# A change to a kernel

A Trainium2 kernel in Tile for eight cores. Each change is traced through the code before it is run; then its result is given, and at the end why.

## The inputs

From the reference program:

~~~python
kernel_name = 'mk_prb_d1_jaxref_r4_0970cb'
_drawn_inputs = setup_float32
def setup_float32(seed: int=0):
    np.random.seed(seed)
    _w = jnp.asarray
    def _L0_attn_setup():
        import jax, jax.numpy as jnp
        import numpy as np
        B, L, D = (2, 512, 256)
        H, HD = (16, 64)
        LD = 64
        key = jax.random.key(0)
        ks = jax.random.split(key, 6)
        s = lambda fan_in: 1.0 / np.sqrt(fan_in)
        x_bld = jax.random.normal(ks[0], (B, L, D), dtype=jnp.float32)
        Wq = jax.random.normal(ks[1], (D, H, HD), dtype=jnp.float32) * s(D)
        Wkv_down = jax.random.normal(ks[2], (D, LD), dtype=jnp.float32) * s(D)
        Wk_up = jax.random.normal(ks[3], (LD, H, HD), dtype=jnp.float32) * s(LD)
        Wv_up = jax.random.normal(ks[4], (LD, H, HD), dtype=jnp.float32) * s(LD)
        Wout = jax.random.normal(ks[5], (H, HD, D), dtype=jnp.float32) * s(H * HD)
        return {'x_bld': x_bld, 'Wq': Wq, 'Wkv_down': Wkv_down, 'Wk_up': Wk_up, 'Wv_up': Wv_up, 'Wout': Wout}
    _L0_attn_in = _L0_attn_setup()
    def _L0_ffn_setup():
        import jax, jax.numpy as jnp
        import numpy as np
        D_MODEL = 256
        key = jax.random.key(0)
        k_x, k_w, k_a1, k_a2 = jax.random.split(key, 4)
        x = jax.random.normal(k_x, (4, 512, D_MODEL), dtype=jnp.float32)
        weight = jax.random.normal(k_w, (D_MODEL, D_MODEL), dtype=jnp.float32) * 0.02
        aux_weight1 = jax.random.normal(k_a1, (D_MODEL, D_MODEL), dtype=jnp.float32) * 0.02
        aux_weight2 = jax.random.normal(k_a2, (D_MODEL, D_MODEL), dtype=jnp.float32) * 0.02
        bias = jnp.zeros((D_MODEL,), dtype=jnp.float32)
        return {'x': x, 'weight': weight, 'aux_weight1': aux_weight1, 'aux_weight2': aux_weight2, 'bias': bias}
    _L0_ffn_in = _L0_ffn_setup()
    _d = {'L0_attn_x_bld': _L0_attn_in['x_bld'], 'L0_attn_Wq': _L0_attn_in['Wq'], 'L0_attn_Wkv_down': _L0_attn_in['Wkv_down'], 'L0_attn_Wk_up': _L0_attn_in['Wk_up'], 'L0_attn_Wv_up': _L0_attn_in['Wv_up'], 'L0_attn_Wout': _L0_attn_in['Wout'], 'L0_ffn_weight': _L0_ffn_in['weight'], 'L0_ffn_aux_weight1': _L0_ffn_in['aux_weight1'], 'L0_ffn_aux_weight2': _L0_ffn_in['aux_weight2'], 'L0_ffn_bias': _L0_ffn_in['bias']}
    _x0 = _d['L0_attn_x_bld']
    _d['L0_attn_x_bld'] = jax.random.normal(jax.random.fold_in(jax.random.key(0), 1), (8, 1024, 256), dtype=_x0.dtype)
    del _x0
    return _d
def setup_float32(seed=0):
    import zlib
    import numpy as np
    out = dict(_drawn_inputs(seed))
    spreads = {'L0_ffn_bias': (0.0, 0.1)}
    factors = {}
    for name, (base, spread) in spreads.items():
        noise = np.random.default_rng([zlib.crc32(name.encode()), seed]).standard_normal(out[name].shape)
        drawn = base * np.exp(spread * noise) if base else spread * noise
        out[name] = jnp.asarray(drawn.astype(out[name].dtype))
    for name, factor in factors.items():
        out[name] = (out[name] * factor).astype(out[name].dtype)
    return out
def setup_inputs():
    return {k: jnp.asarray(v).astype(jnp.bfloat16) for k, v in setup_float32(0).items()}
~~~

## The kernel

This version passes the check below.

~~~python
import concourse.tile as tile
from concourse import bass, mybir
from concourse.libnrt import PhysicalAddress
from concourse.replica_groups import get_dma_mask_from_physical, logical_to_physical_core_id
BF = mybir.dt.bfloat16
F32 = mybir.dt.float32
ACT = mybir.ActivationFunctionType
ALU = mybir.AluOpType
ET = mybir.EngineType
NC = 4
ORDER = (0, 3, 2, 1)
LAST = ORDER[-1]
def input_shard_spec():
    return {"L0_attn_x_bld": (("core_a", "core_b", "hbm"), None, None)}
def kernel(tc, ins, outs):
    nc = tc.nc
    x = ins["L0_attn_x_bld"]
    out = outs[0]
    with (
        tc.sbuf_pool(name="const", bufs=1) as cp,
        tc.sbuf_pool(name="work", bufs=2) as wp,
        tc.sbuf_pool(name="pp", bufs=8) as pp,
        tc.psum_pool(name="ps", bufs=2) as sps,
        tc.psum_pool(name="po", bufs=2) as ops,
        tc.psum_pool(name="pm", bufs=2) as mps,
    ):
        recv = cp.tile([128, 8, 8, 256], BF, name="recv")
        with tc.collective(replica_groups=[list(range(8))], shared_outs=[recv[:]], sems=NC + 1) as cc:
            with tc.manual_schedule(engines={ET.PE, ET.Activation, ET.DVE, ET.Pool}):
                body(tc, nc, cc, ins, x, out, recv, cp, wp, pp, sps, ops, mps)
def body(tc, nc, cc, ins, x, out, recv, cp, wp, pp, sps, ops, mps):
    warm = cp.tile([128, 512], BF, name="warm")
    nc.vector.memset(warm[:], 0.0)
    x_sb = cp.tile([128, 8, 256], BF, name="x_sb")
    xr = x[0].rearrange("(t p) d -> p t d", p=128)
    kv_sb = cp.tile([128, 1024], BF, name="kv_sb")
    wq_sb = cp.tile([128, 2, 1024], BF, name="wq_sb")
    wqr = ins["L0_attn_Wq"].rearrange("(c p) h k -> p c (h k)", p=128)
    wd_sb = cp.tile([128, 2, 2, 64], BF, name="wd_sb")
    wdr = ins["L0_attn_Wkv_down"].rearrange("(c p) l -> p c l", p=128)
    wo_sb = cp.tile([128, 8, 256], BF, name="wo_sb")
    w1_sb = cp.tile([128, 2, 256], BF, name="w1_sb")
    w2_sb = cp.tile([128, 2, 256], BF, name="w2_sb")
    w3_sb = cp.tile([128, 2, 256], BF, name="w3_sb")
    bias_sb = cp.tile([128, 256], BF, name="bias_sb")
    ident = cp.tile([128, 128], BF, name="ident")
    nc.sync.dma_start(out=x_sb[:, 0:2, :], in_=xr[:, 0:2, :])
    nc.scalar.dma_start(out=kv_sb[0:64, :], in_=ins["L0_attn_Wk_up"].rearrange("c h k -> c (h k)"))
    nc.sync.dma_start(out=wq_sb[:, :, 0:512], in_=wqr[:, :, 0:512])
    nc.scalar.dma_start(out=kv_sb[64:128, :], in_=ins["L0_attn_Wv_up"].rearrange("c h k -> c (h k)"))
    nc.sync.dma_start(out=x_sb[:, 2:4, :], in_=xr[:, 2:4, :])
    nc.scalar.dma_start(out=wd_sb[:, :, 0, :], in_=wdr)
    nc.sync.dma_start(out=wq_sb[:, :, 512:1024], in_=wqr[:, :, 512:1024])
    nc.sync.dma_start(out=x_sb[:, 4:6, :], in_=xr[:, 4:6, :])
    nc.sync.dma_start(out=x_sb[:, 6:8, :], in_=xr[:, 6:8, :])
    nc.sync.dma_start(out=wo_sb[:], in_=ins["L0_attn_Wout"].rearrange("(j s) k o -> (s k) j o", s=2))
    nc.sync.dma_start(out=w1_sb[:], in_=ins["L0_ffn_weight"].rearrange("(c p) o -> p c o", p=128))
    nc.sync.dma_start(out=w2_sb[:], in_=ins["L0_ffn_aux_weight1"].rearrange("(c p) o -> p c o", p=128))
    nc.sync.dma_start(out=w3_sb[:], in_=ins["L0_ffn_aux_weight2"].rearrange("(c p) o -> p c o", p=128))
    nc.sync.dma_start(out=bias_sb[:], in_=ins["L0_ffn_bias"][None, :].to_broadcast([128, 256]))
    nhalf = cp.tile([128, 2], F32, name="nhalf")
    nc.gpsimd.memset(nhalf[:], -0.5)
    nc.gpsimd.memset(ident[:], 1.0)
    nc.gpsimd.affine_select(out=ident[:], in_=ident[:], pattern=[[-1, 128]], compare_op=ALU.is_equal,
                            fill=0.0, base=0, channel_multiplier=1)
    wkbd = cp.tile([128, 8, 128], BF, name="wkbd")
    wvbd = cp.tile([128, 8, 128], BF, name="wvbd")
    nc.vector.memset(wkbd[:], 0.0)
    nc.vector.memset(wvbd[:], 0.0)
    lat_aug = cp.tile([128, 8, 65], BF, name="lat_aug")
    nc.vector.memset(lat_aug[:, :, 64:65], 1.0)
    flip = [0]
    def stage(shape, dt):
        flip[0] += 1
        if flip[0] % 2:
            return mps.tile(shape, dt, name="m")
        return ops.tile(shape, dt, name="o")
    def misc(shape, dt):
        return mps.tile(shape, dt, name="m")
    st = cp.tile([128, 8, 6], F32, name="st")
    mv = cp.tile([128, 8, 2], F32, name="mv")
    rstd = cp.tile([128, 8, 1], F32, name="rstd")
    xn = cp.tile([128, 8, 256], BF, name="xn")
    xnT = cp.tile([128, 2, 1024], BF, name="xnT")
    def ln_stats(i):
        for t in (2 * i, 2 * i + 1):
            nc.vector.bn_stats(out=st[:, t, :], in_=x_sb[:, t, :])
            nc.vector.bn_aggr(out=mv[:, t, :], in_=st[:, t, :])
        t2 = slice(2 * i, 2 * i + 2)
        nc.gpsimd.tensor_scalar_add(rstd[:, t2, :], mv[:, t2, 1:2], 1e-5)
        nc.gpsimd.tensor_tensor(out=rstd[:, t2, :], in0=rstd[:, t2, :], in1=nhalf[:, :, None], op=ALU.pow)
    def ln_norm(i, eng):
        for t in (2 * i, 2 * i + 1):
            eng.tensor_scalar(out=xn[:, t, :], in0=x_sb[:, t, :], scalar1=mv[:, t, 0:1],
                              scalar2=rstd[:, t, :], op0=ALU.subtract, op1=ALU.mult)
    def evac(eng, out_, in_):
        if eng == "A":
            nc.scalar.copy(out=out_, in_=in_)
        else:
            nc.vector.tensor_copy(out=out_, in_=in_)
    def xn_t(i, alloc, eng):
        pt = alloc([128, 2, 2, 128], BF)
        for c in range(2):
            for k in range(2):
                nc.tensor.transpose(pt[:, c, k, :], xn[:, 2 * i + k, c * 128:(c + 1) * 128], ident[:])
        evac(eng, xnT[:, :, i * 256:(i + 1) * 256], pt[:].rearrange("p c k q -> p c (k q)"))
    wqT = cp.tile([128, 8, 2, 128], BF, name="wqT")
    wqk = cp.tile([128, 2, 8, 128], BF, name="wqk")
    wvo = cp.tile([128, 8, 256], BF, name="wvo")
    w12T = cp.tile([128, 2, 256], BF, name="w12T")
    w1T = cp.tile([128, 2, 256], BF, name="w1T")
    wf = cp.tile([128, 2, 256], BF, name="wf")
    xf = cp.tile([128, 8, 256], F32, name="xf")
    def kv_t(dst, col, js, alloc, engs):
        pt = alloc([128, 4, 128], BF)
        for i, j in enumerate(js):
            nc.tensor.transpose(pt[:, i, :], kv_sb[:, j * 128:(j + 1) * 128], ident[:])
        for s in range(2):
            h = slice(s * 64, s * 64 + 64)
            evac(engs[s], dst[h, js[0]:js[-1] + 1, h], pt[h, :, col:col + 64])
    def wq_t(jj, alloc, eng):
        pt = alloc([128, 2, 2, 128], BF)
        for k in range(2):
            for c in range(2):
                nc.tensor.transpose(pt[:, k, c, :], wq_sb[:, c, (2 * jj + k) * 128:(2 * jj + k + 1) * 128], ident[:])
        evac(eng, wqT[:, 2 * jj:2 * jj + 2].rearrange("p a b c -> p (a b c)"), pt[:].rearrange("p a b c -> p (a b c)"))
    def wqk_mm(half, c, alloc, eng):
        pw = alloc([128, 4, 128], F32)
        for i in range(4):
            j = 4 * half + i
            nc.tensor.matmul(pw[:, i, :], lhsT=wqT[:, j, c, :], rhs=wkbd[:, j, :], start=True, stop=True)
        evac(eng, wqk[:, c, 4 * half:4 * half + 4, :], pw[:])
    latT = cp.tile([128, 1024], BF, name="latT")
    def lat(i, alloc, engs):
        pl = alloc([128, 384], F32)
        q = slice(i * 256, i * 256 + 256)
        for c in range(2):
            nc.tensor.matmul(pl[:, 0:256], lhsT=wd_sb[:, c, :, :].rearrange("p a l -> p (a l)"),
                             rhs=xnT[:, c, q], start=(c == 0), stop=(c == 1))
        for k in range(2):
            t = 2 * i + k
            for c in range(2):
                nc.tensor.matmul(pl[:, 256 + 64 * k:320 + 64 * k], lhsT=xnT[:, c, t * 128:(t + 1) * 128],
                                 rhs=wd_sb[:, c, 0, :], start=(c == 0), stop=(c == 1))
        evac(engs[0], latT[:, q], pl[:, 0:256])
        evac(engs[1], lat_aug[:, 2 * i:2 * i + 2, 0:64], pl[:, 256:384].rearrange("p (a b) -> p a b", a=2))
    def wvo_mm(i, eng="D"):
        pw = misc([128, 2, 256], F32)
        for k in range(2):
            nc.tensor.matmul(pw[:, k, :], lhsT=wvbd[:, 2 * i + k, :], rhs=wo_sb[:, 2 * i + k, :], start=True, stop=True)
        evac(eng, wvo[:, 2 * i:2 * i + 2], pw[:])
    def w1_t():
        pt = misc([128, 2, 2, 128], BF)
        for c in range(2):
            for k in range(2):
                nc.tensor.transpose(pt[:, k, c, :], w1_sb[:, c, k * 128:(k + 1) * 128], ident[:])
        nc.vector.tensor_copy(out=w1T[:].rearrange("p a b -> p (a b)"), in_=pt[:].rearrange("p a b c -> p (a b c)"))
    def wf_mm(dst, lh, rh):
        pw = misc([128, 2, 256], F32)
        for m in range(2):
            for c in range(2):
                nc.tensor.matmul(pw[:, m, :], lhsT=lh[:, c, m * 128:(m + 1) * 128], rhs=rh[:, c, :],
                                 start=(c == 0), stop=(c == 1))
        nc.vector.tensor_copy(out=dst[:], in_=pw[:])
    hbs = {}
    def ffn_a(i):
        pf = misc([128, 2, 256], F32)
        for k in range(2):
            for c in range(2):
                t = 2 * i + k
                nc.tensor.matmul(pf[:, k, :], lhsT=xnT[:, c, t * 128:(t + 1) * 128], rhs=wf[:, c, :],
                                 start=(c == 0), stop=(c == 1))
        hbs[i] = wp.tile([128, 2, 256], F32, name="hb")
        nc.vector.tensor_add(hbs[i][:], pf[:], bias_sb[:, None, :].to_broadcast([128, 2, 256]))
    def ffn_b(i):
        nc.scalar.activation(out=hbs[i][:], in_=hbs[i][:], func=ACT.Tanh)
        nc.gpsimd.tensor_add(xf[:, 2 * i:2 * i + 2, :], hbs[i][:], x_sb[:, 2 * i:2 * i + 2, :])
    qT = cp.tile([128, NC, 8, 256], BF, name="qT")
    def qproj(c, j, eng="D", alloc=misc):
        pq = alloc([128, 256], F32)
        for k in range(2):
            nc.tensor.matmul(pq[:], lhsT=wqk[:, k, j, :], rhs=xnT[:, k, c * 256:(c + 1) * 256],
                             start=(k == 0), stop=(k == 1))
        evac(eng, qT[:, c, j, :], pq[:])
    rall = cp.tile([128, NC, 8, 2, 2], F32, name="rall")
    outt = cp.tile([128, NC, 2, 256], BF, name="outt")
    ons = {c: cp.tile([128, 2, 8, 128], BF, name=f"on{c}") for c in range(NC)}
    oTs = {c: cp.tile([128, 8, 256], BF, name=f"oT{c}") for c in range(NC)}
    def y_half(c, qb):
        py = misc([128, 256], F32)
        for j in range(8):
            nc.tensor.matmul(py[:], lhsT=oTs[c][:, j, qb * 128:(qb + 1) * 128], rhs=wvo[:, j, :],
                             start=(j == 0), stop=(j == 7))
        nc.vector.tensor_add(outt[:, c, qb], py[:], xf[:, 2 * c + qb, :])
    def send(ci, c, tt):
        lo, hi = tt[0] - 2 * c, tt[-1] - 2 * c + 1
        for arm in tc.SwitchCoreId([ET.Pool, ET.SP], n=128):
            me = arm.logical % 8
            base = arm.logical - me
            dst = logical_to_physical_core_id(base, arm.node_id_4)
            dpa = PhysicalAddress.from_phys(dst, node_id=arm.node_id_4)
            if me == 0:
                orr = out.rearrange("b (t p) d -> p b t d", p=128)
                nc.sync.dma_start(out=orr[:, 0, tt[0]:tt[-1] + 1, :], in_=outt[:, c, lo:hi])
            else:
                mask = get_dma_mask_from_physical(arm.pa.phys, dst)
                cc.remote_dma(recv[:, me, tt[0]:tt[-1] + 1, :], outt[:, c, lo:hi], remote_sem=cc.sems[ci],
                              pid=dpa.pnc, routing_id=dpa.rid, dma_engine_mask=mask)
    def receive(ci, tt, engs):
        for arm in tc.SwitchCoreId([ET.Pool, ET.SP, ET.Activation], n=128):
            me = arm.logical % 8
            base = arm.logical - me
            dst = logical_to_physical_core_id(base, arm.node_id_4)
            if me == 0:
                cc.wait_entry_barrier(synchronizes=[recv[:]])
                inc = 0
                for r in range(1, 8):
                    p = logical_to_physical_core_id(base + r, arm.node_id_4)
                    inc += bin(get_dma_mask_from_physical(p, dst)).count("1")
                cc.wait_inc(cc.sems[ci], inc, acquire=[recv[:]])
                orr = out.rearrange("b (t p) d -> p b t d", p=128)
                for i, t in enumerate(tt):
                    engs[i].dma_start(out=orr[:, 1:8, t, :], in_=recv[:, 1:8, t, :])
    def s_part(c, j, g):
        sp = sps.tile([128, 2, 512], F32, name="s")
        pt = pp.tile([128, 2, 512], BF, name="pt")
        if g < c:
            blocks = [(2 * g, 0, 0), (2 * g + 1, 256, 0)]
            w = 512
        else:
            blocks = [(2 * c, 0, 0), (2 * c + 1, 256, 128)]
            w = 384
        for kb, col, q0 in blocks:
            for s in range(2):
                h = slice(s * 64, s * 64 + 64)
                nc.tensor.matmul(sp[:, s, col:col + 256 - q0], lhsT=latT[h, kb * 128:(kb + 1) * 128],
                                 rhs=qT[h, c, j, q0:256], start=True, stop=True)
        nc.scalar.activation(out=pt[:, :, 0:w], in_=sp[:, :, 0:w], func=ACT.Exp, scale=0.125)
        if g == c:
            v = pt[:].rearrange("p s (b q) -> p s b q", b=2)[:, :, :, 0:128]
            nc.gpsimd.affine_select(out=v, in_=v, pattern=[[0, 2], [0, 2], [1, 128]], compare_op=ALU.is_ge,
                                    fill=0.0, base=0, channel_multiplier=-1)
        return pt, blocks
    pos = {}
    seen = {}
    def pv_part(c, j, pt, blocks):
        first = (c, j) not in pos
        if first:
            pos[c, j] = ops.tile([128, 2, 2, 65], F32, name="o")
            seen[c, j] = 0
        po = pos[c, j]
        for kb, col, q0 in blocks:
            for qb in range(q0 // 128, 2):
                for s in range(2):
                    o = col + qb * 128 - q0
                    nc.tensor.matmul(po[:, qb, s, :], lhsT=pt[:, s, o:o + 128], rhs=lat_aug[:, kb, :],
                                     start=first, stop=True, skip_group_check=True)
                    first = False
        seen[c, j] += 1
        if seen[c, j] == c + 1:
            nc.vector.reciprocal(out=rall[:, c, j], in_=po[:, :, :, 64])
            nc.vector.tensor_mul(ons[c][:, :, j, :].rearrange("p b (s k) -> p b s k", s=2), po[:, :, :, 0:64],
                                 rall[:, c, j][:, :, :, None].to_broadcast([128, 2, 2, 64]))
            return True
        return False
    def tr(c, j):
        pt = misc([128, 2, 128], BF)
        for qb in range(2):
            nc.tensor.transpose(pt[:, qb, :], ons[c][:, qb, j, :], ident[:])
        nc.vector.tensor_copy(out=oTs[c][:, j, :], in_=pt[:].rearrange("p a b -> p (a b)"))
    ws = sps.tile([128, 2, 512], F32, name="s")
    for _ in range(6):
        nc.tensor.matmul(ws[:, 0, :], lhsT=warm[:, 0:128], rhs=warm[:], start=True, stop=True)
    ln_stats(0)
    ln_norm(0, nc.vector)
    kv_t(wkbd, 0, [0, 1, 2, 3], stage, "AA")
    kv_t(wkbd, 0, [4, 5, 6, 7], stage, "AA")
    xn_t(0, stage, "D")
    nc.gpsimd.tensor_copy(out=wd_sb[:, :, 1, :], in_=wd_sb[:, :, 0, :])
    wq_t(0, stage, "A")
    wq_t(1, stage, "D")
    lat(0, stage, "DD")
    wqk_mm(0, 0, stage, "A")
    wqk_mm(0, 1, stage, "D")
    wq_t(2, stage, "A")
    wq_t(3, stage, "A")
    for j in range(4):
        qproj(0, j, "AD"[j % 2], stage)
    for i in (1, 2, 3):
        ln_stats(i)
        ln_norm(i, nc.gpsimd)
    G = []
    for c in ORDER:
        for j in range(8):
            G += [(c, j, g) for g in [c] + list(range(c))]
    B = [G[i:i + 2] for i in range(0, len(G), 2)]
    nb = len(B)
    first_b = {}
    last_b = {}
    for b, gs in enumerate(B):
        for (c, j, g) in gs:
            first_b.setdefault((c, j), b)
            last_b[c, j] = b
    fill = {}
    def at(b, *fs):
        fill.setdefault(b, []).extend(fs)
    def L(f, *a):
        return lambda: f(*a)
    at(0, L(wqk_mm, 1, 0, misc, "A"), L(wqk_mm, 1, 1, misc, "D"), L(xn_t, 1, misc, "D"))
    at(1, *[L(qproj, 0, j, "AD"[j % 2]) for j in range(4, 8)])
    at(1, L(xn_t, 2, misc, "D"))
    at(2, L(xn_t, 3, misc, "D"), L(lat, 1, misc, "DD"), L(lat, 2, misc, "DD"), L(lat, 3, misc, "DD"))
    at(3, *[L(qproj, 3, j, "AD"[j % 2]) for j in range(0, 4)])
    at(4, L(qproj, 3, 4), L(qproj, 3, 5))
    at(5, L(qproj, 3, 6), L(qproj, 3, 7))
    b = 6
    at(b, L(kv_t, wvbd, 64, [0, 1, 2, 3], misc, "DD"))
    at(b + 1, L(kv_t, wvbd, 64, [4, 5, 6, 7], misc, "DD"))
    at(b + 2, L(wvo_mm, 0), L(w1_t))
    at(b + 3, L(wvo_mm, 1), L(wf_mm, w12T, w2_sb, w1T))
    at(b + 4, L(wvo_mm, 2), L(wf_mm, wf, w12T, w3_sb))
    at(b + 5, L(wvo_mm, 3))
    for i in range(4):
        at(b + 6 + 2 * i, L(ffn_a, i))
        at(b + 7 + 2 * i, L(ffn_b, i))
    for k in range(2, NC):
        c = ORDER[k]
        b0, b1 = first_b[ORDER[k - 1], 0], first_b[c, 0]
        for j in range(8):
            at(b1 - 8 + j, L(qproj, c, j))
    yb = {}
    yb[ORDER[0]] = b + 9
    for k in range(1, NC - 1):
        yb[ORDER[k]] = last_b[ORDER[k], 7] + 4
    for k in range(NC - 1):
        c = ORDER[k]
        at(yb[c], L(y_half, c, 0))
        at(yb[c] + 1, L(y_half, c, 1))
        at(yb[c] + 3, L(send, k, c, (2 * c, 2 * c + 1)))
        at(yb[c] + 7, L(receive, k, (2 * c, 2 * c + 1), (nc.sync, nc.sync)))
    ylast = {}
    def y_last(j):
        if j == 0:
            ylast[0] = misc([128, 2, 256], F32)
        for qb in range(2):
            nc.tensor.matmul(ylast[0][:, qb, :], lhsT=oTs[LAST][:, j, qb * 128:(qb + 1) * 128], rhs=wvo[:, j, :],
                             start=(j == 0 and qb == 0), stop=(j == 7), skip_group_check=True)
    pend = {}
    t1, t2, y1, y2 = [], [], [], []
    b = 0
    while b < nb or pend or t1 or t2 or y1 or y2:
        if b < nb:
            pend[b] = [(g, s_part(*g)) for g in B[b]]
        done = []
        for (g, (pt, blocks)) in sorted(pend.pop(b - 1, []), key=lambda z: (z[0][1], z[0][2] == z[0][0])):
            if pv_part(g[0], g[1], pt, blocks):
                done.append(g[:2])
        for (c, j) in t1:
            tr(c, j)
            if c == LAST:
                y1.append(j)
        t1 = done
        for j in y2:
            y_last(j)
        y2, y1 = y1, []
        for f in fill.pop(b, []):
            f()
        b += 1
    assert not fill, fill
    c = LAST
    for qb in range(2):
        nc.vector.tensor_add(outt[:, c, qb], ylast[0][:, qb, :], xf[:, 2 * c + qb, :])
        send(NC - 1 + qb, c, (2 * c + qb,))
    receive(NC - 1, (2 * c,), (nc.sync,))
    receive(NC, (2 * c + 1,), (nc.scalar,))
~~~

## The check

Each version is built for the chip and then run in the instruction-level simulator with its race detector on. The run must end, and the outputs must be finite and agree with the reference within bounds. A version can fail by a data race, a semaphore race, a deadlock, NaN or inf, wrong values, a read of memory that it has not written, or a refusal by the build. The simulator fills memory that was never written with NaN and refuses most reads of bytes that still belong to an earlier tile. Tile gives a tile its slot at its first write; tiles of one tag take their slots in the order in which the code first writes them, while other ready work may be reordered; a deadlock over slots is found when the kernel is built. The race detector takes semaphore waits and drains, with what follows from them, as order. Queue order serves between TensorE's matmuls and transposes, except in the row-tile case below; on another engine it does not order a compute instruction's write after an earlier compute instruction's read, whatever the distance. It also counts as data races, when nothing orders them, two engines on one PSUM bank and 32-partition quadrant, reads included; two matmuls from different row tiles of one tiling mode into one bank and quadrant; and two Pool instructions in which different Q7 cores both read or both write the same 16 partitions, the cores being counted from each operand's start partition. A wait on an engine's compute instruction covers its earlier compute instructions. Most reads of SBUF or PSUM bytes last written under another tensor's name are refused, padding included.

## Change 1, to the kernel above

~~~diff
--- before.py
+++ after.py
@@ -20,9 +20,9 @@
         tc.sbuf_pool(name="const", bufs=1) as cp,
         tc.sbuf_pool(name="work", bufs=2) as wp,
         tc.sbuf_pool(name="pp", bufs=8) as pp,
-        tc.psum_pool(name="ps", bufs=2) as sps,
-        tc.psum_pool(name="po", bufs=2) as ops,
-        tc.psum_pool(name="pm", bufs=2) as mps,
+        tc.psum_pool(name="ps", bufs=1) as sps,
+        tc.psum_pool(name="po", bufs=1) as ops,
+        tc.psum_pool(name="pm", bufs=1) as mps,
     ):
         recv = cp.tile([128, 8, 8, 256], BF, name="recv")
         with tc.collective(replica_groups=[list(range(8))], shared_outs=[recv[:]], sems=NC + 1) as cc:
@@ -72,9 +72,11 @@
     flip = [0]
     def stage(shape, dt):
         flip[0] += 1
-        if flip[0] % 2:
-            return mps.tile(shape, dt, name="m")
-        return ops.tile(shape, dt, name="o")
+        n = ("m", "s0", "o", "s1", "s2")[flip[0] % 5]
+        return {"m": mps, "o": ops}.get(n, sps).tile(shape, dt, name=n)
+    def stage2(shape, dt):
+        flip[0] += 1
+        return (mps, sps)[flip[0] % 2].tile(shape, dt, name=("m", "s2")[flip[0] % 2])
     def misc(shape, dt):
         return mps.tile(shape, dt, name="m")
     st = cp.tile([128, 8, 6], F32, name="st")
@@ -177,11 +179,12 @@
         nc.gpsimd.tensor_add(xf[:, 2 * i:2 * i + 2, :], hbs[i][:], x_sb[:, 2 * i:2 * i + 2, :])
     qT = cp.tile([128, NC, 8, 256], BF, name="qT")
     def qproj(c, j, eng="D", alloc=misc):
-        pq = alloc([128, 256], F32)
-        for k in range(2):
-            nc.tensor.matmul(pq[:], lhsT=wqk[:, k, j, :], rhs=xnT[:, k, c * 256:(c + 1) * 256],
-                             start=(k == 0), stop=(k == 1))
-        evac(eng, qT[:, c, j, :], pq[:])
+        pq = alloc([128, 2, 256], F32)
+        for i in range(2):
+            for k in range(2):
+                nc.tensor.matmul(pq[:, i, :], lhsT=wqk[:, k, j + i, :], rhs=xnT[:, k, c * 256:(c + 1) * 256],
+                                 start=(k == 0), stop=(k == 1))
+        evac(eng, qT[:, c, j:j + 2, :], pq[:])
     rall = cp.tile([128, NC, 8, 2, 2], F32, name="rall")
     outt = cp.tile([128, NC, 2, 256], BF, name="outt")
     ons = {c: cp.tile([128, 2, 8, 128], BF, name=f"on{c}") for c in range(NC)}
@@ -221,8 +224,11 @@
                 orr = out.rearrange("b (t p) d -> p b t d", p=128)
                 for i, t in enumerate(tt):
                     engs[i].dma_start(out=orr[:, 1:8, t, :], in_=recv[:, 1:8, t, :])
+    sflip = [0]
     def s_part(c, j, g):
-        sp = sps.tile([128, 2, 512], F32, name="s")
+        sflip[0] += 1
+        n = sflip[0] % (2 if c in (ORDER[0], LAST) else 3)
+        sp = sps.tile([128, 2, 512], F32, name=f"s{n}")
         pt = pp.tile([128, 2, 512], BF, name="pt")
         if g < c:
             blocks = [(2 * g, 0, 0), (2 * g + 1, 256, 0)]
@@ -263,13 +269,15 @@
                                  rall[:, c, j][:, :, :, None].to_broadcast([128, 2, 2, 64]))
             return True
         return False
-    def tr(c, j):
-        pt = misc([128, 2, 128], BF)
-        for qb in range(2):
-            nc.tensor.transpose(pt[:, qb, :], ons[c][:, qb, j, :], ident[:])
-        nc.vector.tensor_copy(out=oTs[c][:, j, :], in_=pt[:].rearrange("p a b -> p (a b)"))
-    ws = sps.tile([128, 2, 512], F32, name="s")
-    for _ in range(6):
+    def tr(items):
+        pt = misc([128, len(items), 2, 128], BF)
+        for i, (c, j) in enumerate(items):
+            for qb in range(2):
+                nc.tensor.transpose(pt[:, i, qb, :], ons[c][:, qb, j, :], ident[:])
+        for i, (c, j) in enumerate(items):
+            nc.vector.tensor_copy(out=oTs[c][:, j, :], in_=pt[:, i].rearrange("p a b -> p (a b)"))
+    ws = sps.tile([128, 2, 512], F32, name="s2")
+    for _ in range(7):
         nc.tensor.matmul(ws[:, 0, :], lhsT=warm[:, 0:128], rhs=warm[:], start=True, stop=True)
     ln_stats(0)
     ln_norm(0, nc.vector)
@@ -279,91 +287,86 @@
     nc.gpsimd.tensor_copy(out=wd_sb[:, :, 1, :], in_=wd_sb[:, :, 0, :])
     wq_t(0, stage, "A")
     wq_t(1, stage, "D")
-    lat(0, stage, "DD")
+    ln_stats(1)
     wqk_mm(0, 0, stage, "A")
     wqk_mm(0, 1, stage, "D")
+    lat(0, stage, "DD")
     wq_t(2, stage, "A")
     wq_t(3, stage, "A")
-    for j in range(4):
-        qproj(0, j, "AD"[j % 2], stage)
-    for i in (1, 2, 3):
-        ln_stats(i)
-        ln_norm(i, nc.gpsimd)
+    qproj(0, 0, "D", stage)
+    ln_norm(1, nc.vector)
+    qproj(0, 2, "A", stage)
+    ln_stats(2)
+    ln_norm(2, nc.vector)
     G = []
     for c in ORDER:
         for j in range(8):
             G += [(c, j, g) for g in [c] + list(range(c))]
     B = [G[i:i + 2] for i in range(0, len(G), 2)]
     nb = len(B)
-    first_b = {}
-    last_b = {}
-    for b, gs in enumerate(B):
-        for (c, j, g) in gs:
-            first_b.setdefault((c, j), b)
-            last_b[c, j] = b
+    start = {c: min(b for b in range(nb) if any(g[0] == c for g in B[b])) for c in ORDER}
     fill = {}
     def at(b, *fs):
         fill.setdefault(b, []).extend(fs)
     def L(f, *a):
         return lambda: f(*a)
-    at(0, L(wqk_mm, 1, 0, misc, "A"), L(wqk_mm, 1, 1, misc, "D"), L(xn_t, 1, misc, "D"))
-    at(1, *[L(qproj, 0, j, "AD"[j % 2]) for j in range(4, 8)])
-    at(1, L(xn_t, 2, misc, "D"))
-    at(2, L(xn_t, 3, misc, "D"), L(lat, 1, misc, "DD"), L(lat, 2, misc, "DD"), L(lat, 3, misc, "DD"))
-    at(3, *[L(qproj, 3, j, "AD"[j % 2]) for j in range(0, 4)])
-    at(4, L(qproj, 3, 4), L(qproj, 3, 5))
-    at(5, L(qproj, 3, 6), L(qproj, 3, 7))
-    b = 6
-    at(b, L(kv_t, wvbd, 64, [0, 1, 2, 3], misc, "DD"))
-    at(b + 1, L(kv_t, wvbd, 64, [4, 5, 6, 7], misc, "DD"))
-    at(b + 2, L(wvo_mm, 0), L(w1_t))
-    at(b + 3, L(wvo_mm, 1), L(wf_mm, w12T, w2_sb, w1T))
-    at(b + 4, L(wvo_mm, 2), L(wf_mm, wf, w12T, w3_sb))
-    at(b + 5, L(wvo_mm, 3))
-    for i in range(4):
-        at(b + 6 + 2 * i, L(ffn_a, i))
-        at(b + 7 + 2 * i, L(ffn_b, i))
-    for k in range(2, NC):
-        c = ORDER[k]
-        b0, b1 = first_b[ORDER[k - 1], 0], first_b[c, 0]
-        for j in range(8):
-            at(b1 - 8 + j, L(qproj, c, j))
-    yb = {}
-    yb[ORDER[0]] = b + 9
-    for k in range(1, NC - 1):
-        yb[ORDER[k]] = last_b[ORDER[k], 7] + 4
+    def spread(b0, b1, fs):
+        for i, f in enumerate(fs):
+            at(b0 + (i * (b1 - b0)) // len(fs), f)
+    def late_ln(i):
+        ln_stats(i)
+        ln_norm(i, nc.vector)
+    at(0, L(wqk_mm, 1, 0, stage2, "A"), L(wqk_mm, 1, 1, stage2, "D"), L(xn_t, 1, stage2, "D"), L(late_ln, 3))
+    at(1, L(qproj, 0, 4, "A", stage2), L(qproj, 0, 6, "D", stage2), L(xn_t, 2, stage2, "A"), L(lat, 1, stage2, "DD"))
+    at(2, L(xn_t, 3, stage2, "A"), L(lat, 2, stage2, "DD"))
+    at(3, L(lat, 3, stage2, "DD"), L(qproj, 3, 0, "A", stage2), L(qproj, 3, 2, "D"))
+    c1, c2, c3 = (start[c] for c in ORDER[1:])
+    at(c1, L(qproj, 3, 4))
+    at(c1 + 1, L(qproj, 3, 6))
+    spread(c1 + 2, c2, [L(kv_t, wvbd, 64, [0, 1, 2, 3], misc, "DD"), L(kv_t, wvbd, 64, [4, 5, 6, 7], misc, "DD"),
+                        L(wvo_mm, 0), L(w1_t), L(wvo_mm, 1), L(wf_mm, w12T, w2_sb, w1T), L(wvo_mm, 2),
+                        L(wf_mm, wf, w12T, w3_sb), L(wvo_mm, 3)] + [L(qproj, ORDER[2], j) for j in (0, 2, 4, 6)]
+           + [L(ffn_a, 0)])
+    at(c2 + 1, L(ffn_b, 0))
+    spread(c2, c3, [L(y_half, ORDER[0], 0), L(y_half, ORDER[0], 1), L(ffn_a, 3), L(y_half, ORDER[1], 0),
+                    L(ffn_b, 3), L(y_half, ORDER[1], 1)]
+           + [L(qproj, ORDER[3], j) for j in (0, 2, 4, 6)] + [L(ffn_a, 2), L(ffn_a, 1), L(ffn_b, 2)])
+    at(c3, L(ffn_b, 1))
+    at(c3 + 2, L(y_half, ORDER[2], 0))
+    at(c3 + 4, L(y_half, ORDER[2], 1))
+    yb = [c2, c2 + 5, c3 + 2]
     for k in range(NC - 1):
         c = ORDER[k]
-        at(yb[c], L(y_half, c, 0))
-        at(yb[c] + 1, L(y_half, c, 1))
-        at(yb[c] + 3, L(send, k, c, (2 * c, 2 * c + 1)))
-        at(yb[c] + 7, L(receive, k, (2 * c, 2 * c + 1), (nc.sync, nc.sync)))
+        at(yb[k] + 4, L(send, k, c, (2 * c, 2 * c + 1)))
+        at(yb[k] + 8, L(receive, k, (2 * c, 2 * c + 1), (nc.sync, nc.sync)))
     ylast = {}
     def y_last(j):
         if j == 0:
-            ylast[0] = misc([128, 2, 256], F32)
+            ylast[0] = sps.tile([128, 2, 256], F32, name="s2")
         for qb in range(2):
             nc.tensor.matmul(ylast[0][:, qb, :], lhsT=oTs[LAST][:, j, qb * 128:(qb + 1) * 128], rhs=wvo[:, j, :],
                              start=(j == 0 and qb == 0), stop=(j == 7), skip_group_check=True)
     pend = {}
-    t1, t2, y1, y2 = [], [], [], []
+    done, ys = [], []
     b = 0
-    while b < nb or pend or t1 or t2 or y1 or y2:
+    while b < nb or pend or done or ys:
         if b < nb:
             pend[b] = [(g, s_part(*g)) for g in B[b]]
-        done = []
-        for (g, (pt, blocks)) in sorted(pend.pop(b - 1, []), key=lambda z: (z[0][1], z[0][2] == z[0][0])):
+        for j in ys:
+            y_last(j)
+        ys = []
+        fl = fill.pop(b, [])
+        if done:
+            tr(done)
+            ys = [j for (c, j) in done if c == LAST]
+            done = []
+        pv = sorted(pend.pop(b - 1, []), key=lambda z: (z[0][1], z[0][2] == z[0][0]))
+        for i, (g, (pt, blocks)) in enumerate(pv):
             if pv_part(g[0], g[1], pt, blocks):
                 done.append(g[:2])
-        for (c, j) in t1:
-            tr(c, j)
-            if c == LAST:
-                y1.append(j)
-        t1 = done
-        for j in y2:
-            y_last(j)
-        y2, y1 = y1, []
-        for f in fill.pop(b, []):
+            if i == 0 and len(fl) > 1:
+                fl.pop(0)()
+        for f in fl:
             f()
         b += 1
     assert not fill, fill
~~~

### Trace

1. Hunks in order.
 - Pools: `ps`, `po` and `pm` go to `bufs=1`.
 - `stage` now rotates over tags m, s0, o, s1, s2; the new `stage2` alternates m and s2.
 - `qproj` does two `j` at once into one [128, 2, 256] F32 tile and evacuates `qT[:, c, j:j + 2, :]`.
 - `s_part` picks tag `s{n}`: modulo 2 for chunks 0 and 1, modulo 3 for chunks 3 and 2.
 - `tr` takes a list; `ws` moves to tag s2 and gets seven matmuls.
 - The prologue is reordered: `ln_stats(1)` is early, `lat(0)` comes after `wqk_mm`, and layer norms 1 and 2 run on DVE.
 - The fill schedule is rewritten with `start`, `spread`, `late_ln` and new `yb`.
 - `ylast` takes tag s2; the main loop issues `y_last`, then `tr`, then `pv_part` with one fill item between.

2. PSUM space. s0, s1 and s2 are [128, 2, 512] F32, 4096 bytes, two banks each: six banks. Tag o is at most 2048 bytes (`[128, 2, 65]`-type tiles are smaller, `stage` tiles reach 2048), one bank; m is one bank. 6 + 1 + 1 = 8, which is exactly the eight banks the Trainium skill's PSUM page gives. The largest m tile is `[128, 2, 256]` F32 = 2048 bytes, so it fits.

3. `qproj` grouping. Slice `i=0` receives k=0 with start and k=1 without, then `i=1` starts in the same bank. Does that second start damage the first group? The PSUM page says `first_mm` clears bits over the bank but not data, and group 0 takes no more matmuls after that. The values stand. `wqk` needs j and j+1: `qproj(0, 0)` and `qproj(0, 2)` use j 0..3 from `wqk_mm(0, ·)`; `qproj(0, 4)` and `(0, 6)` run in fill 1, after `wqk_mm(1, ·)` in fill 0. `s_part(0, 4, 0)` is in batch 2. Closed.

4. Batch numbers. ORDER is 0, 3, 2, 1; groups per chunk are 8, 32, 24 and 16, two per batch. Chunk 0 fills batches 0..3, chunk 3 fills 4..19, chunk 2 fills 20..31, chunk 1 fills 32..39. So `nb` = 40, c1 = 4, c2 = 20, c3 = 32.

5. Single-slot tags: can PE wait for a release that lies later in the code? In chunk 2, batch 21 holds (2,0,1) and (2,1,2). The sort by j finishes j=0, with `reciprocal` and `tensor_mul` emitted, before the `o` tile of j=1 is first written. Every m and s2 staging tile is evacuated inside the function that makes it. `ylast` holds s2 to the end: (1,0) finishes in `pv_part` at trip 33, `tr` runs at 34, `y_last(0)` at 35; chunk 1 uses only s0 and s1, and no `stage2` call comes after trip 3. No cycle over slots.

6. Inputs of chunk 3. `xn_t(3)` and `lat(2)` come in fill 2, `lat(3)`, `qproj(3, 0)` and `qproj(3, 2)` in fill 3, before `s_part(3, 0, 3)` at trip 4. `late_ln(3)` in fill 0 precedes `xn_t(3)`. `qproj(3, 4)` at trip 4 and `(3, 6)` at 5 precede j=4 at batch 12. These reads are covered.

7. `spread(c1 + 2, c2, ...)`: 14 items over trips 6..19, one each. The two `kv_t` go to 6 and 7, `wvo_mm(0)` to 8, `w1_t` to 9, the first `wf_mm` to 11, the second to 13, `wvo_mm(3)` to 14, `qproj(2, 0/2/4/6)` to 15..18, `ffn_a(0)` to 19. Weights come before users, and `wvo` is complete by 14.

8. `spread(c2, c3, ...)`: 6 + 4 + 3 = 13 items at trip 20 + (i·12)//13. Item 0, `y_half(0, 0)`: 20. Item 1, `y_half(0, 1)`: 20 + 12//13 = 20. Item 2, `ffn_a(3)`: 21. Item 3, `y_half(3, 0)`: 22. Item 4, `ffn_b(3)`: 23. Item 5, `y_half(3, 1)`: 24. Items 6..9, `qproj(1, ·)`: 25..28. `ffn_a(2)` 29, `ffn_a(1)` 30, `ffn_b(2)` 31; then `ffn_b(1)` at 32. Separately `at(c2 + 1, L(ffn_b, 0))` puts `ffn_b(0)` at 21.

9. Who writes `xf` before `y_half` reads it? `y_half` ends in `nc.vector.tensor_add(outt[:, c, qb], py[:], xf[:, 2 * c + qb, :])`. The only writer of `xf` is `ffn_b`: `nc.gpsimd.tensor_add(xf[:, 2 * i:2 * i + 2, :], hbs[i][:], ...)`. At trip 20, `y_half(0, 0)` reads `xf[:, 0, :]` and `y_half(0, 1)` reads `xf[:, 1, :]`. The writer for both, `ffn_b(0)`, is emitted at trip 21. No earlier call of `ffn_b` exists, so these reads precede every write to the tile in the code.

10. Could another order save it? The loop at trip 20 takes `fl` = [`y_half(0, 0)`, `y_half(0, 1)`], pops the first after the first `pv_part` and calls the rest after the second. Trip 21 comes afterwards. DVE is under `manual_schedule`, and dependencies follow from code order: the Pool write is a write after the read, never its source. No line initialises `xf`, since it is a bare `cp.tile([128, 8, 256], F32, name="xf")`. In the earlier kernel `ffn_b(0)` sat at trip 13 and `y_half(0, 0)` at 15, so this is new.

11. The same pattern repeats for chunk 3: `y_half(3, 0)` at 22 reads `xf[:, 6, :]`, and `ffn_b(3)` writes it at 23. `y_half(3, 1)` at 24 is covered. Chunk 2's `y_half` at 34 and 36 follow `ffn_b(2)` at 31, and the last additions follow `ffn_b(1)` at 32.

12. Remaining places. `hb` with two slots: a0, b0, a3, b3, a2, a1, b2, b1 has at most two live. `tr` for (3, 7) runs at 21, before `y_half(3, 0)` at 22; (2, 7) at 33, before 34. `send(0)` at 24 follows the writes of `outt[:, 0]`; `send(1)` at 29 follows trip 24; `send(2)` at 38 follows 36. Semaphore indices 0..4 and their counts are unaltered.

13. Weighing. Space, slots and semaphores close. The read of `xf` before its first write holds on every schedule, because the writer follows it in code order. At trip 20 that tile has had no write, so it is a read of never-written memory. NaN in `outt` would be its consequence, which makes the read itself the likelier first report. The forecast is a failure by reading memory not yet written.

Verdict before the run: it reads memory that it has not written, or goes out of bounds (chance of passing: 3 in 100).

### Result

The version read memory that it had not written, or went out of bounds.

~~~text
concourse.bass_interp.WorkerFailure: Worker process crashed during simulation: 1 (exit code 1), 2 (exit code 1), 3 (exit code 1), 4 (exit code 1), 5 (exit code 1), 6 (exit code 1), 7 (exit code 1), 8 (exit code 1)
Worker 1 raised RuntimeError: Attempt to read data for sbuf tensor xf_165 (id: 33) accessed memory that's uninitialized
(The other workers' errors are in this exception's `raised`, and on stderr.)
~~~

## Trying a fix

Steps 9 and 10 found this fault: `xf_165` is the tile `xf`, whose slice 0 `y_half(0, 0)` reads at trip 20, before `ffn_b(0)` at 21. Step 11 names the same slip for chunk 3, trips 22 and 23. Each `ffn_b` must precede its chunk's first `y_half`.

~~~diff
--- before.py
+++ after.py
@@ -328,7 +328,7 @@
                         L(wf_mm, wf, w12T, w3_sb), L(wvo_mm, 3)] + [L(qproj, ORDER[2], j) for j in (0, 2, 4, 6)]
            + [L(ffn_a, 0)])
-    at(c2 + 1, L(ffn_b, 0))
-    spread(c2, c3, [L(y_half, ORDER[0], 0), L(y_half, ORDER[0], 1), L(ffn_a, 3), L(y_half, ORDER[1], 0),
-                    L(ffn_b, 3), L(y_half, ORDER[1], 1)]
+    at(c2, L(ffn_b, 0))
+    spread(c2, c3, [L(y_half, ORDER[0], 0), L(y_half, ORDER[0], 1), L(ffn_a, 3), L(ffn_b, 3),
+                    L(y_half, ORDER[1], 0), L(y_half, ORDER[1], 1)]
            + [L(qproj, ORDER[3], j) for j in (0, 2, 4, 6)] + [L(ffn_a, 2), L(ffn_a, 1), L(ffn_b, 2)])
     at(c3, L(ffn_b, 1))
~~~

At trip 20 `ffn_b(0)` now heads the fill list and is popped first, ahead of both `y_half(0, ·)`; `ffn_a(0)` stays at 19. For chunk 3 the calls fall on 21, 22, 23 and 24, and `send(1)` on 29. The item count stays 13, `hb` never has more than two live tiles, and PSUM use is unchanged. The remaining risk is a second fault hidden in the rewritten schedule. Chance of passing: 90 in 100.

The patched version passed the check.

The run confirms that the patched version reads no unwritten memory and passes the simulator's check; it was not run on a chip. It does not test the two moves separately. The patch cures the fault by order in the code, so each `y_half` now depends on the Pool write of its `xf` slice: `ffn_b(0)` and `ffn_b(3)` come one trip earlier, and `y_half(3, 0)` one later. For chunk 0, moving its two `y_half` calls past trip 21 would also serve, as long as they stay before `send(0)` at 24; chunk 3 would still need its own swap.

## Why change 1 failed

Tile takes its dependencies from code order. A writer placed after its reader gives only a write after a read, so no wait can supply the bytes. The message names the tile; the order of writer and reader follows from the code, as steps 9 and 10 trace it.

Before the change the trips kept the order for both chunks: chunk 3 had `ffn_b(3)` at 19 and its first `y_half` at 23. A chip would be harmed (not run): `outt` would take stale bytes as the residual and FFN term, is not recomputed, and `send` ships it.

The trace in hindsight. The forecast was right, by the right cause. Steps 8 to 10 decided it: the trip arithmetic for 13 items, then the single writer of `xf` against its first readers. Recounted, the batch starts 4, 20 and 32, the spread trips 20 to 31, and the sends at 24, 29 and 38 all hold.

One harmless slip: step 2 says "`[128, 2, 65]`-type tiles"; the `po` tile is `[128, 2, 2, 65]` F32, 1040 bytes, still under one bank.

Step 11's second misplacement is real in the code, though the message does not show it, since chunk 0's reads come first; the patched version has neither. It leaves the bank, slot and single-tag arrangements of steps 2 to 5 unaltered, and its pass supports their closing in the simulator.

To carry over. When a change rewrites a fill schedule built from computed trip numbers, list for each slice of a tile the trips of the writes that its readers need and the trip of its first reader, including the order inside one trip's list.
